# A change to a kernel

A Trainium2 kernel in Tile for eight cores. Each change is traced through the code before it is run; then its result is given, and at the end why.

## The inputs

From the reference program:

~~~python
kernel_name = 'mk_conv_seq_d2_conv_nchw96_r2_13c71b'
~~~

The reference program's inputs, by name, type and shape, before any split over the cores:

~~~text
x: bfloat16 [16, 48, 32, 32]
L0_conv_fc1_w: bfloat16 [48, 48]
L0_conv_fc1_b: bfloat16 [48]
L0_conv_fc1_s: bfloat16 [48]
L0_conv_fc1_t: bfloat16 [48]
L0_conv_ew: bfloat16 [96, 96]
L0_conv_eb: bfloat16 [96]
L0_conv_es: bfloat16 [96]
L0_conv_et: bfloat16 [96]
L0_conv_fc2_w: bfloat16 [48, 96]
L0_conv_fc2_b: bfloat16 [48]
L0_conv_fc2_s: bfloat16 [48]
L0_conv_fc2_t: bfloat16 [48]
L1_conv_w_f: bfloat16 [192, 96, 3, 3]
L1_conv_b_f: bfloat16 [192]
L1_conv_w_b: bfloat16 [192, 96, 3, 3]
L1_conv_b_b: bfloat16 [192]
L1_conv_w_proj: bfloat16 [48, 96]
L1_conv_gamma: bfloat16 [48]
L1_conv_beta: bfloat16 [48]
~~~

## The kernel

This version passes the check below.

~~~python
from contextlib import ExitStack
import numpy as np
from concourse import mybir
import concourse.bass as bass
F32 = mybir.dt.float32
BF = mybir.dt.bfloat16
U32 = mybir.dt.uint32
U16 = mybir.dt.uint16
AF = mybir.ActivationFunctionType
OP = mybir.AluOpType
AX = mybir.AxisListType
def input_shard_spec():
    return {"x": (("core_a", "core_b", "hbm"), None, None, None)}
def _consts():
    p = np.arange(128)
    eye = np.eye(128, dtype=np.float32)
    off = {}
    cols = []
    n = 0
    def put(name, a):
        nonlocal n
        off[name] = (n, n + a.shape[1])
        cols.append(a.astype(np.float32))
        n += a.shape[1]
    put("I", eye)
    put("IH", 0.5 * eye)
    put("IQ", 0.25 * eye)
    i2 = (p[:, None] % 64 == np.arange(64)[None]).astype(np.float32)
    put("NEG", -64.0 * i2)
    put("I2", i2)
    put("BO", -0.5 * (p[:, None] // 64 == p[None] // 64))
    put("MK", np.repeat((p[:, None] % 8 == np.arange(8)[None]).astype(np.float32), 64, axis=1))
    sel = np.zeros((128, 8, 128), np.float32)
    for q in range(128):
        sel[q, (q % 64) // 8, (q // 64) * 64:(q // 64) * 64 + 64] = 1
    nA = n
    put("SEL", sel.reshape(128, 1024))
    r = np.zeros((128, 2, 128), np.float32)
    r[np.arange(48), 0, np.arange(48)] = 1
    r[np.arange(48), 1, 64 + np.arange(48)] = 1
    put("R", r.reshape(128, 256))
    cb = np.concatenate(cols, 1)
    import ml_dtypes
    cb = cb.astype(ml_dtypes.bfloat16)
    cmb = ((p[:, None] % 64 == p[None] % 64) & (p[:, None] % 64 < 48)) / 16.0
    cf = np.concatenate([eye, (p % 64)[:, None], cmb], 1).astype(np.float32)
    return cb, off, cf, nA
def kernel(tc, ins, outs):
    nc = tc.nc
    out = outs[0][:, :, :, :]
    pe, act, dve, pool, sp = nc.tensor, nc.scalar, nc.vector, nc.gpsimd, nc.sync
    ET = mybir.EngineType
    cbn, off, cfn, nA = _consts()
    cbd = nc.inline_tensor(cbn, "kcb")
    cfd = nc.inline_tensor(cfn, "kcf")
    idd = [nc.dram_tensor("idx_scratch%d" % i, (2, 4096), BF) for i in range(2)]
    ins = {k: v[tuple(slice(None) for _ in v.shape)] for k, v in ins.items()}
    x = ins["x"]
    with tc.tile_pool(name="c", bufs=1) as cp, tc.tile_pool(name="w", bufs=2) as wp, \
            tc.tile_pool(name="za", bufs=2, space=bass.MemoryType.PSUM) as zap, \
            tc.tile_pool(name="zb", bufs=2, space=bass.MemoryType.PSUM) as zbp, \
            tc.tile_pool(name="pw", bufs=1, space=bass.MemoryType.PSUM) as pw_pool, \
            tc.tile_pool(name="ps", bufs=3, space=bass.MemoryType.PSUM) as pp, \
            tc.manual_schedule(engines={ET.PE, ET.Activation, ET.DVE, ET.Pool, ET.SP}):
        def ps(name):
            return pp.tile([128, 512], F32, name=name, tag="w")
        def psa(name):
            return zap.tile([128, 512], F32, name=name, tag="za")
        def psb(name):
            return zbp.tile([128, 512], F32, name=name, tag="zb")
        act.preload_act_table_set("sqrt_and_others")
        dm = cp.tile([128, 512], BF, name="dm")
        dve.memset(dm[:], 0.0)
        x2 = cp.tile([96, 2, 32, 32], BF, name="x2")
        xs = x.rearrange("b c h w -> c b (h w)")
        act.dma_start(out=x2[0:48].rearrange("c b h w -> c b (h w)"), in_=xs)
        act.dma_start(out=x2[48:96].rearrange("c b h w -> c b (h w)"), in_=xs)
        cb = cp.tile([128, cbn.shape[1]], BF, name="cb")
        fw = cp.tile([48, 48], BF, name="fw")
        cf = cp.tile([128, cfn.shape[1]], F32, name="cf")
        prm = {}
        def pcol(name, key, rows, n):
            t_ = cp.tile([128, 1], BF, name="prm_" + name)
            prm[name] = t_
            if len(rows) == 2:
                dve.memset(t_[:], 0.0)
            for r0 in rows:
                sp.dma_start(out=t_[r0:r0 + n], in_=ins[key].unsqueeze(1))
        x1 = cp.tile([128, 32, 2, 34], BF, name="x1")
        hs = cp.tile([128, 32, 2, 34], BF, name="hs")
        WX = cp.tile([128, 3, 4, 128], BF, name="WX")
        WH = cp.tile([128, 3, 4, 128], BF, name="WH")
        BT = cp.tile([128, 2, 8, 96], BF, name="BT")
        WcT = cp.tile([98, 2, 96], BF, name="WcT")
        xw = cp.tile([98, 2, 8, 2, 64], BF, name="xw")
        F = cp.tile([96, 2, 128], BF, name="F")
        PJ = cp.tile([128, 2, 128], BF, name="PJ")
        xn = cp.tile([128, 2, 8, 48], F32, name="xn")
        ysb = cp.tile([128, 4, 2, 4, 32], BF, name="ysb")
        xg = cp.tile([128, 4, 2, 4, 32], BF, name="xg")
        ally = cp.tile([128, 8, 4, 256], BF, name="ally")
        allx = cp.tile([128, 8, 1024], BF, name="allx")
        alls = cp.tile([128, 8, 2], F32, name="alls")
        wpj = cp.tile([48, 128], BF, name="wpj")
        snd = cp.tile([128, 2], F32, name="snd")
        mh = cp.tile([128, 1], F32, name="mh")
        sp.dma_start(out=fw[:], in_=ins["L0_conv_fc1_w"])
        pcol("fs", "L0_conv_fc1_s", (0,), 48)
        pcol("fb", "L0_conv_fc1_b", (0,), 48)
        pcol("ft", "L0_conv_fc1_t", (0,), 48)
        sp.dma_start(out=cb[:, 0:384], in_=cbd[:, 0:384])
        sp.dma_start(out=cf[:], in_=cfd[:])
        sp.dma_start(out=cb[:, 384:nA], in_=cbd[:, 384:nA])
        ewt = cp.tile([96, 96], BF, name="ewt")
        sp.dma_start(out=ewt[:], in_=ins["L0_conv_ew"])
        pcol("es", "L0_conv_es", (0,), 96)
        pcol("eb", "L0_conv_eb", (0,), 96)
        pcol("et", "L0_conv_et", (0,), 96)
        sp.dma_start(out=cb[:, nA:], in_=cbd[:, nA:])
        f2w = cp.tile([48, 96], BF, name="f2w")
        sp.dma_start(out=f2w[:], in_=ins["L0_conv_fc2_w"])
        pcol("s2", "L0_conv_fc2_s", (0, 64), 48)
        pcol("b2", "L0_conv_fc2_b", (0, 64), 48)
        pcol("t2", "L0_conv_fc2_t", (0, 64), 48)
        dve.memset(wpj[:], 0.0)
        sp.dma_start(out=wpj[:].rearrange("o (d c) -> o d c", d=2)[:, :, 0:48],
                     in_=ins["L1_conv_w_proj"].rearrange("o (d c) -> o d c", d=2))
        pcol("ga", "L1_conv_gamma", (0, 64), 48)
        pcol("be", "L1_conv_beta", (0, 64), 48)
        def C(name, rows=slice(None)):
            a, b = off[name]
            return cb[rows, a:b]
        def P(name, n=128):
            return prm[name][0:n]
        I = C("I")
        IF = cf[:, 0:128]
        jcol = cf[:, 128:129]
        CMB = cf[:, 129:257]
        warm = pw_pool.tile([128, 512], F32, name="warm")
        def dummy(k=1, n=208):
            for _ in range(k):
                pe.matmul(warm[:, 0:n], lhsT=dm[:, 0:128], rhs=dm[:, 0:n], start=True, stop=True)
        whl = cp.tile([96, 3, 98], BF, name="whl")
        Ts = [None] * 33
        Ts[0] = wp.tile([112, 4, 64], F32, name="T", bufs=3)
        dve.memset(whl[:, 1, 96:98], 0.0)
        dve.memset(Ts[0][:, 3], 0.0)
        dve.memset(snd[:], 0.0)
        dve.memset(mh[:], 1e-5)
        pool.memset(xw[96:98].rearrange("p a b c d -> p (a b c d)").bitcast(U32), 0x3F803F80)
        pool.memset(F[:].rearrange("p a b -> p (a b)").bitcast(U32), 0)
        pool.memset(PJ[:].rearrange("p a b -> p (a b)").bitcast(U32), 0)
        wraw = cp.tile([128, 4 * 864], BF, name="wraw")
        for d, k in enumerate(("L1_conv_w_f", "L1_conv_w_b")):
            src = ins[k].rearrange("(g o) i a b -> o g (i a b)", g=4)
            dst = wraw[:].rearrange("p (g f) -> p g f", g=4)
            pool.dma_start(out=dst[64 * d:64 * d + 48], in_=src)
        def pads(t_):
            v_ = t_[:].rearrange("p s b w -> p (s b) w")
            pool.memset(v_[0:128, :, 0:34:33], 0.0)
        dummy(k=22)
        x2v = x2[:].rearrange("c b (wr r) (wc k) -> c b wr r wc k", wr=4, wc=4)
        WR = [(0, 3), (1, 2)]
        def xwcopy(hf, w, fn):
            for b in range(2):
                o_ = xw[0:96, hf, 4 * b:4 * b + 4, w, :].rearrange("p q (r k) -> p r q k", r=8)
                fn(o_, x2v[:, b, WR[hf][w]])
        xwcopy(0, 0, dve.tensor_copy)
        xwcopy(0, 1, act.copy)
        xwcopy(1, 0, pool.tensor_copy)
        xwcopy(1, 1, pool.tensor_copy)
        pls = {}
        def lstm_mm(i):
            xh, kw = divmod(i, 3)
            pl = psa("pl")
            for g in range(4):
                o0 = g * 864 + xh * 432
                sc = ("IH" if g != 2 else "I") if xh == 0 else ("IQ" if g != 2 else "IH")
                for d in range(2):
                    r = slice(64 * d, 64 * d + 48)
                    src = wraw[r, o0:o0 + 432].rearrange("p (i k) -> p i k", k=9)[:, :, 3 + kw]
                    pe.matmul(pl[r, g * 48:g * 48 + 48], lhsT=src, rhs=C(sc)[r, 64 * d:64 * d + 48], start=True, stop=True)
            pls[i] = pl
        def lstm_ev(i):
            xh, kw = divmod(i, 3)
            Wd = (WX, WH)[xh]
            plv = pls[i][:, 0:192].rearrange("p (g o) -> p g o", g=4)
            act.copy(Wd[0:48, kw, :, 0:48], plv[0:48])
            act.copy(Wd[64:112, kw, :, 64:112], plv[64:112])
        weffb = cp.tile([48, 49], F32, name="weffb")
        dve.tensor_scalar(weffb[:, 0:48], fw[:], P("fs", 48), None, OP.mult)
        dve.tensor_scalar(weffb[:, 48:49], P("fb", 48), P("fs", 48), P("ft", 48), OP.mult, OP.add)
        whm = cp.tile([48, 98], BF, name="whm")
        dve.tensor_copy(whm[:, 0:48], weffb[:, 0:48])
        dve.tensor_copy(whm[:, 96:97], weffb[:, 48:49])
        dve.tensor_tensor(whm[:, 48:96], weffb[:, 0:48], whm[:, 0:48], OP.subtract)
        dve.tensor_tensor(whm[:, 97:98], weffb[:, 48:49], whm[:, 96:97], OP.subtract)
        pw = ps("pw")
        pe.matmul(pw[0:98, 0:48], lhsT=whm[:], rhs=I[0:48, 0:48], start=True, stop=True)
        W1T = cp.tile([98, 48], BF, name="W1T")
        act.copy(W1T[:], pw[0:98, 0:48])
        dve.memset(WX[:], 0.0)
        for d, k in enumerate(("L1_conv_b_f", "L1_conv_b_b")):
            bsrc = ins[k].rearrange("(u g o) -> u g o", u=1, g=4)
            sp.dma_start(out=WX[48:49, 1, :, 64 * d:64 * d + 48], in_=bsrc)
            sp.dma_start(out=WX[49:50, 1, 2, 64 * d:64 * d + 48], in_=bsrc[:, 2])
        def pair_ap(hf, p, k=98):
            return xw[0:k, hf, p].rearrange("p w n -> p (w n)")
        ss = cp.tile([128, 2, 8], F32, name="ss")
        mx = cp.tile([128, 2, 8], F32, name="mx")
        rn = cp.tile([128, 2, 8], F32, name="rn")
        sqv = cp.tile([128, 2, 8], F32, name="sqv")
        nods, sqs, Dqs, xnTs, Gs = [], [], [], [], [[], []]
        for hf in range(2):
            nd = ps("nd")
            ndv = nd[:, 0:384].rearrange("p (q c) -> p q c", q=8)
            for p in range(8):
                pe.matmul(ndv[:, p], lhsT=pair_ap(hf, p), rhs=W1T[:], start=(p == 0), stop=True, skip_group_check=True)
            nods.append(ndv)
        for hf in range(2):
            sq = wp.tile([128, 384], F32, name="sq")
            act.activation(sq[:], nods[hf], AF.Square)
            sqs.append(sq)
        def norms(hf):
            dve.tensor_reduce(ss[:, hf], sqs[hf][:].rearrange("p (q c) -> p q c", q=8), AX.X, OP.add)
            dve.tensor_scalar(mx[:, hf], ss[:, hf], 1e-24, None, OP.max)
            dve.tensor_scalar(sqv[:, hf], ss[:, hf], 1e24, 1.0, OP.mult, OP.min)
            act.activation(mx[:, hf], mx[:, hf], AF.Sqrt)
            Dq = wp.tile([128, 8, 64], BF, name="Dq")
            pool.tensor_tensor(Dq[:], C("I2").unsqueeze(1).to_broadcast([128, 8, 64]),
                               sqv[:, hf].unsqueeze(2).to_broadcast([128, 8, 64]), OP.mult)
            Dqs.append(Dq)
        def normalize(hf):
            dve.reciprocal(rn[:, hf], mx[:, hf])
            for j in range(2):
                q = slice(4 * j, 4 * j + 4)
                dve.tensor_tensor(xn[:, hf, q], nods[hf][:, q], rn[:, hf, q].unsqueeze(2).to_broadcast([128, 4, 48]), OP.mult)
        def transp(hf, js=(0, 1)):
            if len(xnTs) <= hf:
                xnTs.append([[wp.tile([128, 4, 64], F32, name="xnT%d%d" % (j, w)) for w in range(2)] for j in range(2)])
            xnT = xnTs[hf]
            for j in js:
                pts = [(psa, psb)[j]("pt") for w in range(2)]
                for p in range(4):
                    for w in range(2):
                        r = slice(64 * w, 64 * w + 64)
                        ptv = pts[w][:, 0:256].rearrange("p (q n) -> p q n", q=4)
                        pe.matmul(ptv[64 * w:64 * w + 48, p], lhsT=xn[r, hf, 4 * j + p, :], rhs=IF[r, r], start=True, stop=True)
                for w in range(2):
                    r = slice(64 * w, 64 * w + 48)
                    (act.copy if w == 0 or hf == 1 else dve.tensor_copy)(
                        xnT[j][w][r], pts[w][r, 0:256].rearrange("p (q n) -> p q n", q=4))
        def gram_pre(hf, j):
            G = (psb if (hf, j) == (1, 1) else ps)("G")
            Gv = G[:, 0:256].rearrange("p (q m) -> p q m", q=4)
            pe.matmul(Gv, lhsT=I, rhs=C("NEG").unsqueeze(1).to_broadcast([128, 4, 64]), start=True, stop=False, skip_group_check=True)
            Gs[hf].append(Gv)
        def gram_dq(hf, j):
            pe.matmul(Gs[hf][j], lhsT=C("BO"), rhs=Dqs[hf][:, 4 * j:4 * j + 4], start=False, stop=False, skip_group_check=True)
        def gram(hf, j):
            for p in range(4):
                for w in range(2):
                    a = xnTs[hf][j][w][64 * w:64 * w + 48, p]
                    pe.matmul(Gs[hf][j][64 * w:64 * w + 64, p], lhsT=a, rhs=a, start=False, stop=True, skip_group_check=True)
        esb = cp.tile([96, 1], F32, name="esb")
        pe1 = psa("pe1")
        eT = cp.tile([48, 3, 96], F32, name="eT")
        wc = cp.tile([96, 3, 49], F32, name="wc")
        bA = cp.tile([96, 1], F32, name="bA")
        for j in range(2):
            pe.matmul(pe1[0:48, j * 96:j * 96 + 96], lhsT=ewt[:, 48 * j:48 * j + 48], rhs=I[0:96, 0:96], start=True, stop=True)
        norms(0)
        act.copy(eT[:, 2], pe1[0:48, 0:96])
        act.copy(eT[:, 1], pe1[0:48, 96:192])
        gram_pre(0, 0)
        dummy(k=8)
        esf = cp.tile([96, 1], F32, name="esf")
        normalize(0)
        dve.tensor_tensor(eT[:, 0], eT[:, 2], eT[:, 1], OP.subtract)
        norms(1)
        pool.tensor_copy(esf[:], P("es", 96))
        pool.tensor_scalar(esb[:], P("eb", 96), P("es", 96), P("et", 96), OP.mult, OP.add)
        dummy(k=4)
        transp(0, (0,))
        transp(0, (1,))
        normalize(1)
        pe2 = psa("pe2")
        for j in range(3):
            pe.matmul(pe2[0:96, 49 * j:49 * j + 49], lhsT=eT[:, j], rhs=weffb[:], start=True, stop=True)
        gram_dq(0, 0)
        dummy(k=2)
        gram(0, 0)
        gram_pre(0, 1)
        gram_dq(0, 1)
        gram(0, 1)
        act.activation(wc[:].rearrange("p a b -> p (a b)"), pe2[0:96, 0:147], AF.Identity, scale=esf[:])
        act.preload_act_table_set("gelu_and_others")
        pool.tensor_copy(whl[:, :, 0:48], wc[:, :, 0:48])
        pool.tensor_tensor(whl[:, :, 48:96], wc[:, :, 0:48], whl[:, :, 0:48], OP.subtract)
        pool.tensor_tensor(bA[:], wc[:, 2, 48:49], esb[:], OP.add)
        for j in (0,):
            pool.tensor_copy(whl[:, j, 96:97], bA[:])
            pool.tensor_tensor(whl[:, j, 97:98], bA[:], whl[:, j, 96:97], OP.subtract)
        pool.memset(x1[32:64].rearrange("p a b c -> p (a b c)").bitcast(U32), 0x3F003F00)
        pads(x1)
        ibs, v8s, i8s = [], [], []
        OH1 = cp.tile([128, 8, 512], BF, name="OH1")
        idxB = cp.tile([128, 2, 8, 512], BF, name="idxB")
        Ds = [None, None]
        idxTs = [None, None]
        for hf in range(2):
            v8s.append(cp.tile([128, 8, 8], F32, name="v8_%d" % hf))
            i8s.append(cp.tile([128, 8, 8], U32, name="i8_%d" % hf))
        def topk(hf, p, lag=1):
            if p < 8:
                dve.max(v8s[hf][:, p], Gs[hf][p // 4][:, p % 4])
            if p >= lag:
                dve.max_index(i8s[hf][:, p - lag], v8s[hf][:, p - lag], Gs[hf][(p - lag) // 4][:, (p - lag) % 4])
        def indices(hf):
            ib = wp.tile([128, 64], BF, name="ib")
            dve.tensor_copy(ib[:], i8s[hf][:].rearrange("p a b -> p (a b)"))
            pi = (psa, ps)[hf]("pi")
            for w in range(2):
                r = slice(64 * w, 64 * w + 64)
                pe.matmul(pi[r, 0:64], lhsT=ib[r, :], rhs=I[r, r], start=True, stop=True)
            idxT = wp.tile([128, 64], BF, name="idxT")
            (dve.tensor_copy if hf == 0 else act.copy)(idxT[:], pi[:, 0:64])
            sp.dma_start(out=idd[hf][:, :].rearrange("w (q n) -> (w q) n", n=64), in_=idxT[:])
            idxTs[hf] = idxT
        def idx_bcast(hf, p0, p1):
            for w in range(2):
                srcd = idd[hf][w:w + 1, 512 * p0:512 * p1].to_broadcast([64, 512 * (p1 - p0)])
                sp.dma_start(out=idxB[64 * w:64 * w + 64, hf, p0:p1].rearrange("p a b -> p (a b)"), in_=srcd)
        def make_D(hf):
            D = wp.tile([128, 8, 64], BF, name="D")
            dve.tensor_tensor(D[:], idxTs[hf][:].unsqueeze(1).to_broadcast([128, 8, 64]),
                              C("MK").rearrange("p (a b) -> p a b", a=8), OP.mult)
            Ds[hf] = D
        pf = [None]
        def fc2_weights():
            f2s = cp.tile([48, 96], BF, name="f2s")
            pool.tensor_scalar(f2s[:], f2w[:], P("s2", 48), None, OP.mult)
            pf = psa("pf")
            pe.matmul(pf[0:96, 0:48], lhsT=f2s[:], rhs=I[0:48, 0:48], start=True, stop=True)
            act.copy(F[:, 0, 0:48], pf[0:96, 0:48])
            act.copy(F[:, 1, 64:112], pf[0:96, 0:48])
        be2 = cp.tile([112, 1], F32, name="be2")
        def proj_weights():
            pj = ps("pj")
            pe.matmul(pj[:, 0:48], lhsT=wpj[:], rhs=C("IH")[0:48, 0:48], start=True, stop=True)
            act.copy(PJ[0:48, 0, 0:48], pj[0:48, 0:48])
            act.copy(PJ[64:112, 0, 64:112], pj[64:112, 0:48])
            act.copy(PJ[0:48, 1, 64:112], pj[0:48, 0:48])
            act.copy(PJ[64:112, 1, 0:48], pj[64:112, 0:48])
        for p in range(10):
            topk(0, p, 2)
        pool.memset(WH[:].rearrange("p a b c -> p (a b c)").bitcast(U32), 0)
        pads(hs)
        pool.memset(ysb[96:128].rearrange("p a b c d -> p (a b c d)").bitcast(U32), 0)
        dummy(k=2)
        transp(1)
        pe3 = psa("pe3")
        for j in range(2):
            pe.matmul(pe3[0:98, 96 * j:96 * j + 96], lhsT=whl[:, j], rhs=I[0:96, 0:96], start=True, stop=True)
        act.copy(WcT[:], pe3[0:98, 0:192].rearrange("p (a b) -> p a b", a=2))
        for j in range(2):
            gram_pre(1, j)
            gram_dq(1, j)
            gram(1, j)
        def half_ops(hf, modes):
            ops = []
            st = {}
            def add(eng, cost, fn, *a):
                ops.append((eng, cost, fn, a))
            hm = wp.tile([96, 8, 2, 64], BF, name="hm")
            hmT = wp.tile([128, 8, 96], BF, name="hmT")
            bts = {}
            def bt_mm(q):
                pb = (psa, ps)[hf]("pbt")
                for p in range(4):
                    pe.matmul(pb[:, p * 96:p * 96 + 96], lhsT=pair_ap(hf, 4 * q + p, 96), rhs=WcT[0:96, 1], start=True, stop=True)
                bts[q] = pb
            def bt_ev(q):
                act.copy(BT[:, hf, 4 * q:4 * q + 4], bts[q][:, 0:384].rearrange("p (a b) -> p a b", a=4))
            def oh_mm(p):
                pb = (psa, ps)[hf]("pbc")
                pe.matmul(pb[:], lhsT=C("SEL")[:, 128 * p:128 * p + 128], rhs=Ds[hf][:].rearrange("p a b -> p (a b)"), start=True, stop=True)
                st["pbc", p] = pb
            def oh_ev(p):
                if modes[p] == "P":
                    OH = wp.tile([128, 512], BF, name="OH", bufs=4)
                    dve.tensor_scalar(OH[:], st["pbc", p][:], jcol, None, OP.is_equal)
                elif modes[p] == "S":
                    OH = wp.tile([128, 512], BF, name="OH", bufs=4)
                    dve.tensor_scalar(OH[:], idxB[:, hf, p], jcol, None, OP.is_equal)
                else:
                    OH = OH1[:, p]
                    pool.tensor_scalar(OH, idxB[:, hf, p], jcol, None, OP.is_equal)
                st["OH", p] = OH
            def pgv(p, h):
                if ("pg", p, h) not in st:
                    ns = 5 - h
                    st["pg", p, h] = ps("pg")[:, 0:96 * ns].rearrange("p (s o) -> p s o", s=ns)
                return st["pg", p, h]
            def a_mm(p, h):
                pe.matmul(pgv(p, h), lhsT=pair_ap(hf, p), rhs=WcT[:, 0].unsqueeze(1).to_broadcast([98, 5 - h, 96]),
                          start=(h == 0), stop=True, skip_group_check=True)
            def g_mm(p, h):
                o_ = pgv(p, h)
                for k in range(5 - h):
                    for w in range(2):
                        r = slice(64 * w, 64 * w + 64)
                        kk = 4 * h + k
                        lhs = C("I2")[r] if k == 4 else st["OH", p][r, 64 * kk:64 * kk + 64]
                        pe.matmul(o_[r, k], lhsT=lhs, rhs=BT[r, hf, p], start=(h == 1 and k == 0), stop=True, skip_group_check=True)
            def pair_mm(p):
                a_mm(p, 0)
                g_mm(p, 0)
                g_mm(p, 1)
                a_mm(p, 1)
            def gelu(p, h):
                if p % 2 == 0 and h == 0:
                    st["gl", p // 2] = wp.tile([128, 2, 9, 96], BF, name="gl")
                act.activation(st["gl", p // 2][:, p % 2, (0, 5)[h]:(5, 9)[h]], st["pg", p, h], AF.Gelu)
            def tree(p0, n, lvl):
                gl = st["gl", p0 // 2][:, p0 % 2:p0 % 2 + n]
                o_ = hmT[:, p0:p0 + n]
                if lvl == 0:
                    t1 = st["t1"] = wp.tile([128, n, 4, 96], BF, name="t1_%d" % n)
                    dve.tensor_tensor(t1[:], gl[:, :, 0:4], gl[:, :, 5:9], OP.max)
                elif lvl == 1:
                    t1 = st["t1"]
                    t2 = st["t2"] = wp.tile([128, n, 2, 96], BF, name="t2_%d" % n)
                    dve.tensor_tensor(t2[:], t1[:, :, 0:2], t1[:, :, 2:4], OP.max)
                elif lvl == 2:
                    t2 = st["t2"]
                    dve.tensor_tensor(o_, t2[:, :, 0], t2[:, :, 1], OP.max)
                else:
                    dve.tensor_tensor(o_, o_, gl[:, :, 4], OP.max)
            def hm_mm(b, p0=0, p1=4):
                st["hp", b, p0] = hp = (psb if hf == 0 else ps)("hp")
                for p in range(p0, p1):
                    pe.matmul(hp[0:96, 128 * p:128 * p + 128], lhsT=hmT[:, 4 * b + p], rhs=I, start=(p == p0), stop=True, skip_group_check=True)
            def hm_ev(b, p0=0, p1=4):
                act.copy(hm[:, 4 * b + p0:4 * b + p1], st["hp", b, p0][0:96, 128 * p0:128 * p1].rearrange("p (a w n) -> p a w n", a=p1 - p0, w=2))
            def fc2(sw, b, kk=None):
                qs = slice(4 * b, 4 * b + 4)
                for k in (range(2) if kk is None else (kk,)):
                    w = k ^ sw
                    if b == 0:
                        st["po", sw, k] = (psa if hf == 0 and sw == 0 else ps)("po")
                    o_ = st["po", sw, k][:, 256 * b:256 * b + 256].rearrange("p (q n) -> p q n", q=4)
                    pe.matmul(o_, lhsT=C("R")[0:48, 128 * k:128 * k + 128],
                              rhs=xw[0:48, hf, qs, w], start=(b == 0), stop=False, skip_group_check=True)
                    pe.matmul(o_, lhsT=F[:, k], rhs=hm[:, qs, w], start=False, stop=True, skip_group_check=True)
            def fc2_ev(sw, k, b, h=None):
                wr = WR[hf][k ^ sw]
                rows = slice(64 * k, 64 * k + 48)
                src = st["po", sw, k][rows, 256 * b:256 * b + 256].rearrange("p (q r k) -> p r q k", q=4, r=8)
                if k == 0:
                    dst = x1[rows, 8 * wr:8 * wr + 8, b, 1:33]
                else:
                    s0 = 31 - 8 * wr
                    dst = x1[rows, s0 - 7:s0 + 1, b, 1:33]
                    src = src[:, ::-1]
                dst = dst.rearrange("p r (q k) -> p r q k", q=4)
                if h is not None:
                    dst, src = dst[:, 4 * h:4 * h + 4], src[:, 4 * h:4 * h + 4]
                if k == 0:
                    act.activation(dst, src, AF.Identity, bias=be2[rows])
                else:
                    dve.tensor_scalar(dst, src, be2[rows], None, OP.add)
            return locals()
        def run(ops):
            for eng, cost, fn, a in ops:
                fn(*a)
        H0 = half_ops(0, "PPPPSSSS")
        H1 = half_ops(1, "SSSSSSSS")
        H = H0
        indices(0)
        idx_bcast(0, 4, 8)
        make_D(0)
        for q in range(2):
            H["bt_mm"](q)
            H["bt_ev"](q)
        for i in range(3):
            lstm_mm(i)
            lstm_ev(i)
        for p in (0, 1):
            H["oh_mm"](p)
        H["oh_ev"](0)
        H["oh_ev"](1)
        for p in range(10):
            topk(1, p, 2)
        indices(1)
        idx_bcast(1, 0, 8)
        H["a_mm"](0, 0)
        for p in range(8):
            H["g_mm"](p, 0)
            H["gelu"](p, 0)
            H["g_mm"](p, 1)
            H["a_mm"](p, 1)
            H["gelu"](p, 1)
            if p + 2 < 4:
                H["oh_mm"](p + 2)
            if p + 1 < 8:
                H["a_mm"](p + 1, 0)
            if p + 2 < 8:
                H["oh_ev"](p + 2)
            if p in (1, 3, 5):
                for l in range(4):
                    H["tree"](p - 1, 2, l)
            if p in (2, 3, 4):
                lstm_mm(p + 1)
                lstm_ev(p + 1)
            if p == 4:
                fc2_weights()
                dve.tensor_scalar(be2[:], P("b2", 112), P("s2", 112), P("t2", 112), OP.mult, OP.add)
            if p in (5, 6):
                H1["bt_mm"](p - 5)
                H1["bt_ev"](p - 5)
            if p == 6:
                for l in range(4):
                    H["tree"](p, 1, l)
                H["hm_mm"](0)
                H["hm_ev"](0)
            if p == 7:
                H["fc2"](0, 0)
                for k in range(2):
                    H["fc2_ev"](0, k, 0)
                for l in range(4):
                    H["tree"](p, 1, l)
                H1["oh_ev"](0)
                H1["oh_ev"](1)
                H["hm_mm"](1, 0, 3)
                H["hm_ev"](1, 0, 3)
        dummy(k=8)
        H["hm_mm"](1, 3, 4)
        H["hm_ev"](1, 3, 4)
        H["fc2"](0, 1)
        for h in range(2):
            for k in range(2):
                H["fc2_ev"](0, k, 1, h)
        peq = [[] for _ in range(40)]
        slB = [[] for _ in range(40)]
        slA = [[] for _ in range(40)]
        late = [[] for _ in range(40)]
        def H1f(name, *a):
            return lambda: H1[name](*a)
        for p in range(8):
            t = p
            peq[t] += [H1f("pair_mm", p)]
            slB[t] += [H1f("gelu", p, 0)]
            slA[t] += [H1f("gelu", p, 1)]
            if p + 2 < 8:
                slB[t] += [H1f("oh_ev", p + 2)]
            if p in (2, 4, 6):
                slA[t] += [H1f("tree", p - 2, 2, 0), H1f("tree", p - 2, 2, 1)]
                slA[t + 1] += [H1f("tree", p - 2, 2, 2), H1f("tree", p - 2, 2, 3)]
        peq[7] += [H1f("hm_mm", 0)]
        slA[7] += [H1f("hm_ev", 0)]
        for i, (Hh, k) in enumerate(((H1, 0), (H1, 1), (H0, 0), (H0, 1))):
            tt = 9 + i
            for b in range(2):
                late[tt] += [lambda Hh=Hh, k=k, b=b: Hh["fc2"](1, b, k)]
            for b in range(2):
                late[tt] += [lambda Hh=Hh, k=k, b=b: Hh["fc2_ev"](1, k, b)]
        endq = [H1f("tree", 6, 2, l) for l in range(4)]
        endq += [lambda: dummy(k=6)]
        endq += [H1f("fc2", 0, 0), H1f("fc2_ev", 0, 0, 0), H1f("fc2_ev", 0, 1, 0), H1f("hm_mm", 1), H1f("hm_ev", 1),
                 H1f("fc2", 0, 1), H1f("fc2_ev", 0, 0, 1), H1f("fc2_ev", 0, 1, 1)]
        st6 = cp.tile([112, 4, 6], F32, name="st6")
        yp = None
        yq = warm[:, 256:512]
        BW = "p (b w) -> p b w"
        GORD = "figo"
        GW = {"i": 0, "f": 1, "g": 2, "o": 3}
        za = {}
        zb = {}
        def xpart(u, part):
            if part == 0:
                za[u] = zap.tile([128, 2, 3, 64], F32, name="za", tag="za")
            elif u % 4 == 0:
                zb[u // 4] = zbp.tile([128, 8, 64], F32, name="zb", tag="zb")
            for gi in ((0, 1), (2, 3))[part]:
                if gi < 3:
                    o_ = za[u][:, :, gi]
                    st_ = gi == 0
                else:
                    o_ = zb[u // 4][:, 2 * (u % 4):2 * (u % 4) + 2]
                    st_ = u % 4 == 0
                for kw in (1, 0, 2):
                    pe.matmul(o_.rearrange("p s (b w) -> p s b w", b=2), lhsT=WX[0:112, kw, GW[GORD[gi]]],
                              rhs=x1[0:112, 2 * u:2 * u + 2, :, kw:kw + 32], start=(kw == 1 and st_), stop=False, skip_group_check=True)
        def proj(t):
            nonlocal yp
            s = t - 16
            if s % 4 == 0:
                yp = ps("yp")
            ymm(yp[:, 64 * (s % 4):64 * (s % 4) + 64], t)
        def ymm(dst, t):
            yv = dst.rearrange("p (b w) -> p b w", b=2)
            pe.matmul(yv, lhsT=PJ[0:112, 0], rhs=hs[0:112, t, :, 1:33], start=True, stop=False, skip_group_check=True)
            pe.matmul(yv, lhsT=PJ[0:112, 1], rhs=hs[0:112, 31 - t, :, 1:33], start=False, stop=True, skip_group_check=True)
        def yevac(c, d):
            src = yp[:, 0:256].rearrange("p (s b w) -> p b s w", s=4, b=2)
            if d == 0:
                act.copy(ysb[0:64, c], src[0:64])
            else:
                act.copy(ysb[64:112, c], src[64:112, :, ::-1])
        def ybn(c, bn):
            dve.bn_stats(st6[:, c], bn[0:112, 0:256])
        ccx = ExitStack()
        cc = None
        def ysend(c):
            cc.remote_dma_broadcast_einops(ally[0:64, :, c], ysb[0:64, c].rearrange("p b s w -> p (b s w)"), remote_sem=cc.sems[c], repeat="R p f -> S p R f")
            cc.remote_dma_broadcast_einops(ally[64:128, :, 3 - c], ysb[64:128, c].rearrange("p b s w -> p (b s w)"), remote_sem=cc.sems[c], repeat="R p f -> S p R f")
        TS = 8
        zf = {}
        zo2 = {}
        def xpart2(c, u, part):
            bs = slice(c, c + 1)
            if part == 0:
                zf[c, u] = (zap.tile([128, 2, 3, 32], F32, name="za", tag="za") if c == 0
                            else pp.tile([128, 2, 3, 32], F32, name="za", tag="w"))
                for kw in (1, 0, 2):
                    for gi in range(3):
                        pe.matmul(zf[c, u][:, :, gi], lhsT=WX[0:112, kw, GW[GORD[gi]]], rhs=x1[0:112, 2 * u:2 * u + 2, c, kw:kw + 32],
                                  start=(kw == 1 and gi == 0), stop=False, skip_group_check=True)
            else:
                new = u in (4, 12)
                if new:
                    zo2[c, (u - 4) // 8] = zbp.tile([128, 16, 32], F32, name="zb", tag="zb")
                o_ = zo2[c, (u - 4) // 8][:, 2 * ((u - 4) % 8):2 * ((u - 4) % 8) + 2]
                for kw in (1, 0, 2):
                    pe.matmul(o_, lhsT=WX[0:112, kw, GW["o"]], rhs=x1[0:112, 2 * u:2 * u + 2, c, kw:kw + 32],
                              start=(kw == 1 and new), stop=False, skip_group_check=True)
        def hpart(c, t):
            u = t // 2
            z = zf[c, u][:, t % 2]
            zo = zo2[c, (u - 4) // 8][:, t - 8 - 16 * ((u - 4) // 8)]
            for gi in range(4):
                for kw in range(3):
                    pe.matmul(z[:, gi] if gi < 3 else zo, lhsT=WH[0:112, kw, GW[GORD[gi]]], rhs=hs[0:112, t - 1, c, kw:kw + 32],
                              start=False, stop=(kw == 2), skip_group_check=True)
        ogs, ths = {}, {}
        uvs = {}
        def csl(c):
            return slice(32 * c, 32 * c + 32)
        def c_fig(c, t):
            act.activation(Ts[t][:, 0:3, csl(c)], zf[c, t // 2][0:112, t % 2], AF.Tanh)
        def c_og(c, t):
            u = t // 2
            ogs[c] = wp.tile([112, 32], F32, name="og%d" % c)
            act.activation(ogs[c][:], zo2[c, (u - 4) // 8][0:112, t - 8 - 16 * ((u - 4) // 8)], AF.Tanh)
        def c_uv(c, t):
            T = Ts[t]
            uvs[c] = wp.tile([112, 2, 32], F32, name="uv%d" % c)
            dve.scalar_tensor_tensor(uvs[c][:], T[:, 0:2, csl(c)], 1.0, T[:, 3:1:-1, csl(c)], OP.add, OP.mult)
        def c_c(c, t):
            if Ts[t + 1] is None:
                Ts[t + 1] = wp.tile([112, 4, 64], F32, name="T", bufs=3)
            dve.scalar_tensor_tensor(Ts[t + 1][:, 3, csl(c)], uvs[c][:, 0], 0.5, uvs[c][:, 1], OP.mult, OP.add)
        def c_th(c, t):
            ths[c] = wp.tile([112, 32], F32, name="th%d" % c)
            act.activation(ths[c][:], Ts[t + 1][:, 3, csl(c)], AF.Tanh, scale=0.5)
        def c_hs(c, t):
            dve.scalar_tensor_tensor(hs[0:112, t, c, 1:33], ogs[c][:], 1.0, ths[c][:], OP.add, OP.mult)
        def send_x():
            nonlocal cc
            pool.memset(xg[32:64].rearrange("p c b s w -> p (c b s w)").bitcast(U32), 0)
            pool.memset(xg[96:128].rearrange("p c b s w -> p (c b s w)").bitcast(U32), 0)
            for b in range(2):
                pool.tensor_copy(xg[0:48, :, b], x1[0:48, 16:32, b, 1:33].rearrange("p (c s) w -> p c s w", c=4))
                pool.tensor_copy(xg[64:112, :, b], x1[64:112, 31:15:-1, b, 1:33].rearrange("p (c s) w -> p c s w", c=4))
            cc = ccx.enter_context(tc.collective(replica_groups=[list(range(8))], shared_outs=[ally[:], allx[:], alls[:]], sems=6))
            cc.remote_dma_broadcast_einops(allx[:], xg[:].rearrange("p c b s w -> p (c b s w)"), remote_sem=cc.sems[5], repeat="R p f -> S p R f")
        xpart(0, 0)
        xpart(0, 1)
        for t in range(TS):
            z = za[t // 2][:, t % 2]
            zo = zb[t // 8][:, t % 8]
            if t > 0:
                for gi in range(4):
                    for kw in range(3):
                        pe.matmul((z[:, gi] if gi < 3 else zo).rearrange(BW, b=2), lhsT=WH[0:112, kw, GW[GORD[gi]]], rhs=hs[0:112, t - 1, :, kw:kw + 32],
                                  start=False, stop=(kw == 2), skip_group_check=True)
            u = t // 2 + 1
            if u < 4:
                xpart(u, t % 2)
            for f in peq[t]:
                f()
            T = Ts[t]
            og = wp.tile([112, 64], F32, name="og")
            act.activation(T[:, 0:3], z[0:112], AF.Tanh)
            act.activation(og[:], zo[0:112], AF.Tanh)
            uv = wp.tile([112, 2, 64], F32, name="uv")
            dve.scalar_tensor_tensor(uv[:], T[:, 0:2], 1.0, T[:, 3:1:-1], OP.add, OP.mult)
            Ts[t + 1] = wp.tile([112, 4, 64], F32, name="T", bufs=3)
            dve.scalar_tensor_tensor(Ts[t + 1][:, 3], uv[:, 0], 0.5, uv[:, 1], OP.mult, OP.add)
            for f in slB[t]:
                f()
            th = wp.tile([112, 64], F32, name="th")
            act.activation(th[:], Ts[t + 1][:, 3], AF.Tanh, scale=0.5)
            dve.scalar_tensor_tensor(hs[0:112, t, :, 1:33], og[:].rearrange(BW, b=2), 1.0, th[:].rearrange(BW, b=2), OP.add, OP.mult)
            for f in slA[t]:
                f()
            if t == 2:
                proj_weights()
        for tt in range(8, 10):
            for f in peq[tt] + slB[tt] + slA[tt]:
                f()
            peq[tt], slB[tt], slA[tt] = [], [], []
        for f in endq:
            f()
        for c in range(2):
            xpart2(c, 4, 0)
            xpart2(c, 4, 1)
        fa = [[] for _ in range(40)]
        fb = [[] for _ in range(40)]
        for t in range(20, 32, 4):
            c = (t - 20) // 4
            fb[t] += [lambda c=c: yevac(c, 0)]
            fa[t + 1] += [lambda c=c: ybn(c, yp)]
            fb[t + 1] += [lambda c=c: yevac(c, 1), lambda c=c: ysend(c)]
        for t in range(9, 13):
            fa[t] += late[t][2:3]
            fb[t] += late[t][3:]
        fb[16] += [send_x]
        for t in range(TS, 32):
            u = t // 2 + 1
            swap = u == 12 and t % 2 == 1
            hpart(0, t)
            for f in late[t][:2]:
                f()
            if u < 16 and not swap:
                xpart2(0, u, t % 2)
            dummy(k=1)
            c_fig(0, t)
            c_uv(0, t)
            if t > TS:
                c_th(1, t - 1)
                c_hs(1, t - 1)
            c_og(0, t)
            c_c(0, t)
            if swap:
                xpart2(0, u, 1)
            for f in fa[t]:
                f()
            hpart(1, t)
            if u < 16 and not swap:
                xpart2(1, u, t % 2)
            if t > 16 and not (t % 4 == 1 and t > 17):
                if t % 4 == 2 and t > 18:
                    proj(t - 2)
                proj(t - 1)
            if t > 28:
                ymm(yq[:, 64 * (t - 29):64 * (t - 29) + 64], t - 1)
            dummy(k=1)
            c_th(0, t)
            c_hs(0, t)
            c_fig(1, t)
            c_og(1, t)
            c_uv(1, t)
            c_c(1, t)
            if swap:
                xpart2(1, u, 1)
            for f in fb[t]:
                f()
        c_th(1, 31)
        c_hs(1, 31)
        proj(31)
        ymm(yq[:, 192:256], 31)
        ybn(3, yq)
        yevac(3, 0)
        yevac(3, 1)
        act.preload_act_table_set("sqrt_and_others")
        mv = cp.tile([112, 2], F32, name="mv")
        dve.bn_aggr(mv[:], st6[:])
        dve.tensor_copy(snd[0:112, 0:1], mv[:, 0:1])
        dve.scalar_tensor_tensor(snd[0:112, 1:2], mv[:, 0:1], mv[:, 0:1], mv[:, 1:2], OP.mult, OP.add)
        cc.remote_dma_broadcast_einops(alls[:], snd[:], remote_sem=cc.sems[4], repeat="R p f -> S p R f")
        ysend(3)
        cc.wait_inc(cc.sems[5], 16, acquire=[allx[:]])
        cc.wait_inc(cc.sems[4], 16, acquire=[alls[:]])
        for c in range(4):
            cc.wait_inc(cc.sems[c], 32, acquire=[ally[0:64, :, c], ally[64:128, :, 3 - c]])
        ccx.close()
        ssum = cp.tile([128, 2], F32, name="ssum")
        dve.tensor_reduce(ssum[:], alls[:].rearrange("p r f -> p f r"), AX.X, OP.add)
        pst = ps("pst")
        pe.matmul(pst[:, 0:2], lhsT=CMB, rhs=ssum[:], start=True, stop=True)
        va = cp.tile([128, 4], F32, name="va")
        sb = cp.tile([128, 2], F32, name="sb")
        dve.tensor_scalar(va[:, 1:2], pst[:, 0:1], pst[:, 0:1], pst[:, 1:2], OP.mult, OP.subtract)
        dve.tensor_scalar(va[:, 3:4], pst[:, 0:1], -1.0, P("ga"), OP.mult, OP.mult)
        act.activation(va[:, 2:3], va[:, 1:2], AF.Sqrt, scale=-1.0, bias=mh[:])
        dve.reciprocal(va[:, 2:3], va[:, 2:3])
        dve.scalar_tensor_tensor(sb[:, 1:2], va[:, 3:4], va[:, 2:3], P("be"), OP.mult, OP.add)
        dve.tensor_tensor(sb[:, 0:1], va[:, 2:3], P("ga"), OP.mult)
        ov = out.rearrange("(r b) c h w -> c r b (h w)", r=8)
        yrs, frs, yts = {}, {}, {}
        def fin_act(r):
            yrs[r] = wp.tile([112, 1024], BF, name="yr", bufs=5)
            act.activation(yrs[r][:], ally[0:112, r].rearrange("p c f -> p (c f)"), AF.Relu, scale=sb[0:112, 0:1], bias=sb[0:112, 1:2])
        def fin_dve(r):
            yt = wp.tile([112, 1024], BF, name="yt", bufs=2)
            yrs[r] = wp.tile([112, 1024], BF, name="yrd", bufs=2)
            dve.tensor_scalar(yt[:], ally[0:112, r].rearrange("p c f -> p (c f)"), sb[0:112, 0:1], sb[0:112, 1:2], OP.mult, OP.add)
            yts[r] = yt
        def fin_relu(r):
            dve.tensor_scalar(yrs[r][:], yts[r][:], 0.0, None, OP.max)
        def fin_add(r, eng):
            fr = frs.get(r // 2)
            if fr is None:
                fr = frs[r // 2] = cp.tile([112, 2, 2, 16, 32], BF, name="fr%d" % (r // 2))
            eng.tensor_tensor(fr[:, r % 2].rearrange("p b (c s) w -> p c b (s w)", c=4), yrs[r][:].rearrange("p (c b f) -> p c b f", c=4, b=2),
                              allx[0:112, r].rearrange("p (c b f) -> p c b f", c=4, b=2), OP.add)
        def fin_out(r0, n, q=sp):
            src = frs[r0 // 2][:, r0 % 2:r0 % 2 + n]
            for d in range(2):
                dst = out[2 * r0:2 * r0 + 2 * n, :, 16 - 16 * d:32 - 16 * d, :].rearrange("b c h w -> c b (h w)")
                (sp, q)[d].dma_start(out=dst, in_=src[64 * d:64 * d + 48].rearrange("p r b s w -> p (r b) (s w)"))
        fin_act(1)
        fin_act(4)
        fin_dve(0)
        fin_relu(0)
        fin_add(0, dve)
        fin_out(0, 1, act)
        fin_act(3)
        fin_dve(2)
        fin_add(1, dve)
        fin_out(1, 1, act)
        fin_act(5)
        fin_add(4, pool)
        fin_relu(2)
        fin_dve(6)
        fin_add(2, dve)
        fin_out(2, 1, act)
        fin_act(7)
        fin_add(3, dve)
        fin_out(3, 1, act)
        fin_relu(6)
        fin_add(5, dve)
        fin_out(4, 2, act)
        fin_add(6, dve)
        fin_out(6, 1, act)
        fin_add(7, dve)
        fin_out(7, 1, act)
~~~

## The check

Each version is built for the chip and then run in the instruction-level simulator with its race detector on. The run must end, and the outputs must be finite and agree with the reference within bounds. A version can fail by a data race, a semaphore race, a deadlock, NaN or inf, wrong values, a read of memory that it has not written, or a refusal by the build. The simulator fills memory that was never written with NaN and refuses most reads of bytes that still belong to an earlier tile. Tile gives a tile its slot at its first write; tiles of one tag take their slots in the order in which the code first writes them, while other ready work may be reordered; a deadlock over slots is found when the kernel is built. The race detector takes semaphore waits and drains, with what follows from them, as order. Queue order serves between TensorE's matmuls and transposes, except in the row-tile case below; on another engine it does not order a compute instruction's write after an earlier compute instruction's read, whatever the distance. It also counts as data races, when nothing orders them, two engines on one PSUM bank and 32-partition quadrant, reads included; two matmuls from different row tiles of one tiling mode into one bank and quadrant; and two Pool instructions in which different Q7 cores both read or both write the same 16 partitions, the cores being counted from each operand's start partition. A wait on an engine's compute instruction covers its earlier compute instructions. Most reads of SBUF or PSUM bytes last written under another tensor's name are refused, padding included.

## Change 1, to the kernel above

~~~diff
--- before.py
+++ after.py
@@ -79,13 +79,13 @@
         fw = cp.tile([48, 48], BF, name="fw")
         cf = cp.tile([128, cfn.shape[1]], F32, name="cf")
         prm = {}
-        def pcol(name, key, rows, n):
+        def pcol(name, key, rows, n, q=sp):
             t_ = cp.tile([128, 1], BF, name="prm_" + name)
             prm[name] = t_
             if len(rows) == 2:
                 dve.memset(t_[:], 0.0)
             for r0 in rows:
-                sp.dma_start(out=t_[r0:r0 + n], in_=ins[key].unsqueeze(1))
+                q.dma_start(out=t_[r0:r0 + n], in_=ins[key].unsqueeze(1))
         x1 = cp.tile([128, 32, 2, 34], BF, name="x1")
         hs = cp.tile([128, 32, 2, 34], BF, name="hs")
         WX = cp.tile([128, 3, 4, 128], BF, name="WX")
@@ -106,8 +106,8 @@
         mh = cp.tile([128, 1], F32, name="mh")
         sp.dma_start(out=fw[:], in_=ins["L0_conv_fc1_w"])
         pcol("fs", "L0_conv_fc1_s", (0,), 48)
-        pcol("fb", "L0_conv_fc1_b", (0,), 48)
-        pcol("ft", "L0_conv_fc1_t", (0,), 48)
+        pcol("fb", "L0_conv_fc1_b", (0,), 48, pool)
+        pcol("ft", "L0_conv_fc1_t", (0,), 48, pool)
         sp.dma_start(out=cb[:, 0:384], in_=cbd[:, 0:384])
         sp.dma_start(out=cf[:], in_=cfd[:])
         sp.dma_start(out=cb[:, 384:nA], in_=cbd[:, 384:nA])
@@ -150,11 +150,8 @@
         pool.memset(xw[96:98].rearrange("p a b c d -> p (a b c d)").bitcast(U32), 0x3F803F80)
         pool.memset(F[:].rearrange("p a b -> p (a b)").bitcast(U32), 0)
         pool.memset(PJ[:].rearrange("p a b -> p (a b)").bitcast(U32), 0)
-        wraw = cp.tile([128, 4 * 864], BF, name="wraw")
-        for d, k in enumerate(("L1_conv_w_f", "L1_conv_w_b")):
-            src = ins[k].rearrange("(g o) i a b -> o g (i a b)", g=4)
-            dst = wraw[:].rearrange("p (g f) -> p g f", g=4)
-            pool.dma_start(out=dst[64 * d:64 * d + 48], in_=src)
+        pool.memset(WX[:].rearrange("p a b c -> p (a b c)").bitcast(U32), 0)
+        pool.memset(WH[:].rearrange("p a b c -> p (a b c)").bitcast(U32), 0)
         def pads(t_):
             v_ = t_[:].rearrange("p s b w -> p (s b) w")
             pool.memset(v_[0:128, :, 0:34:33], 0.0)
@@ -169,6 +166,11 @@
         xwcopy(0, 1, act.copy)
         xwcopy(1, 0, pool.tensor_copy)
         xwcopy(1, 1, pool.tensor_copy)
+        wraw = cp.tile([128, 4 * 864], BF, name="wraw")
+        for d, k in enumerate(("L1_conv_w_f", "L1_conv_w_b")):
+            src = ins[k].rearrange("(g o) i a b -> o g (i a b)", g=4)
+            dst = wraw[:].rearrange("p (g f) -> p g f", g=4)
+            pool.dma_start(out=dst[64 * d:64 * d + 48], in_=src)
         pls = {}
         def lstm_mm(i):
             xh, kw = divmod(i, 3)
@@ -199,7 +201,6 @@
         pe.matmul(pw[0:98, 0:48], lhsT=whm[:], rhs=I[0:48, 0:48], start=True, stop=True)
         W1T = cp.tile([98, 48], BF, name="W1T")
         act.copy(W1T[:], pw[0:98, 0:48])
-        dve.memset(WX[:], 0.0)
         for d, k in enumerate(("L1_conv_b_f", "L1_conv_b_b")):
             bsrc = ins[k].rearrange("(u g o) -> u g o", u=1, g=4)
             sp.dma_start(out=WX[48:49, 1, :, 64 * d:64 * d + 48], in_=bsrc)
@@ -269,31 +270,31 @@
         bA = cp.tile([96, 1], F32, name="bA")
         for j in range(2):
             pe.matmul(pe1[0:48, j * 96:j * 96 + 96], lhsT=ewt[:, 48 * j:48 * j + 48], rhs=I[0:96, 0:96], start=True, stop=True)
-        norms(0)
+        gram_pre(0, 0)
         act.copy(eT[:, 2], pe1[0:48, 0:96])
         act.copy(eT[:, 1], pe1[0:48, 96:192])
-        gram_pre(0, 0)
-        dummy(k=8)
+        norms(0)
+        dve.tensor_tensor(eT[:, 0], eT[:, 2], eT[:, 1], OP.subtract)
+        dummy(k=10)
         esf = cp.tile([96, 1], F32, name="esf")
         normalize(0)
-        dve.tensor_tensor(eT[:, 0], eT[:, 2], eT[:, 1], OP.subtract)
         norms(1)
         pool.tensor_copy(esf[:], P("es", 96))
         pool.tensor_scalar(esb[:], P("eb", 96), P("es", 96), P("et", 96), OP.mult, OP.add)
-        dummy(k=4)
+        pe2 = psa("pe2")
+        for j in range(3):
+            pe.matmul(pe2[0:96, 49 * j:49 * j + 49], lhsT=eT[:, j], rhs=weffb[:], start=True, stop=True)
+        act.activation(wc[:].rearrange("p a b -> p (a b)"), pe2[0:96, 0:147], AF.Identity, scale=esf[:])
+        dummy(k=5)
         transp(0, (0,))
         transp(0, (1,))
         normalize(1)
-        pe2 = psa("pe2")
-        for j in range(3):
-            pe.matmul(pe2[0:96, 49 * j:49 * j + 49], lhsT=eT[:, j], rhs=weffb[:], start=True, stop=True)
+        gram_pre(0, 1)
         gram_dq(0, 0)
-        dummy(k=2)
+        gram_dq(0, 1)
+        dummy(k=3)
         gram(0, 0)
-        gram_pre(0, 1)
-        gram_dq(0, 1)
         gram(0, 1)
-        act.activation(wc[:].rearrange("p a b -> p (a b)"), pe2[0:96, 0:147], AF.Identity, scale=esf[:])
         act.preload_act_table_set("gelu_and_others")
         pool.tensor_copy(whl[:, :, 0:48], wc[:, :, 0:48])
         pool.tensor_tensor(whl[:, :, 48:96], wc[:, :, 0:48], whl[:, :, 0:48], OP.subtract)
@@ -316,13 +317,14 @@
                 dve.max(v8s[hf][:, p], Gs[hf][p // 4][:, p % 4])
             if p >= lag:
                 dve.max_index(i8s[hf][:, p - lag], v8s[hf][:, p - lag], Gs[hf][(p - lag) // 4][:, (p - lag) % 4])
-        def indices(hf):
+        def indices(hf, fill=lambda: None):
             ib = wp.tile([128, 64], BF, name="ib")
             dve.tensor_copy(ib[:], i8s[hf][:].rearrange("p a b -> p (a b)"))
             pi = (psa, ps)[hf]("pi")
             for w in range(2):
                 r = slice(64 * w, 64 * w + 64)
                 pe.matmul(pi[r, 0:64], lhsT=ib[r, :], rhs=I[r, r], start=True, stop=True)
+            fill()
             idxT = wp.tile([128, 64], BF, name="idxT")
             (dve.tensor_copy if hf == 0 else act.copy)(idxT[:], pi[:, 0:64])
             sp.dma_start(out=idd[hf][:, :].rearrange("w (q n) -> (w q) n", n=64), in_=idxT[:])
@@ -354,18 +356,19 @@
             act.copy(PJ[64:112, 1, 0:48], pj[64:112, 0:48])
         for p in range(10):
             topk(0, p, 2)
-        pool.memset(WH[:].rearrange("p a b c -> p (a b c)").bitcast(U32), 0)
         pads(hs)
         pool.memset(ysb[96:128].rearrange("p a b c d -> p (a b c d)").bitcast(U32), 0)
-        dummy(k=2)
-        transp(1)
         pe3 = psa("pe3")
         for j in range(2):
             pe.matmul(pe3[0:98, 96 * j:96 * j + 96], lhsT=whl[:, j], rhs=I[0:96, 0:96], start=True, stop=True)
         act.copy(WcT[:], pe3[0:98, 0:192].rearrange("p (a b) -> p a b", a=2))
+        dummy(k=2)
+        transp(1)
         for j in range(2):
             gram_pre(1, j)
             gram_dq(1, j)
+        dummy(k=3)
+        for j in range(2):
             gram(1, j)
         def half_ops(hf, modes):
             ops = []
@@ -477,23 +480,23 @@
         H0 = half_ops(0, "PPPPSSSS")
         H1 = half_ops(1, "SSSSSSSS")
         H = H0
-        indices(0)
-        idx_bcast(0, 4, 8)
-        make_D(0)
         for q in range(2):
             H["bt_mm"](q)
             H["bt_ev"](q)
-        for i in range(3):
+        indices(0, lambda: topk(1, 0, 2))
+        idx_bcast(0, 4, 8)
+        make_D(0)
+        topk(1, 1, 2)
+        topk(1, 2, 2)
+        for p in (0, 1):
+            H["oh_mm"](p)
+        for i in range(2):
             lstm_mm(i)
             lstm_ev(i)
-        for p in (0, 1):
-            H["oh_mm"](p)
         H["oh_ev"](0)
         H["oh_ev"](1)
-        for p in range(10):
+        for p in range(3, 10):
             topk(1, p, 2)
-        indices(1)
-        idx_bcast(1, 0, 8)
         H["a_mm"](0, 0)
         for p in range(8):
             H["g_mm"](p, 0)
@@ -510,9 +513,12 @@
             if p in (1, 3, 5):
                 for l in range(4):
                     H["tree"](p - 1, 2, l)
-            if p in (2, 3, 4):
-                lstm_mm(p + 1)
-                lstm_ev(p + 1)
+            if p == 1:
+                indices(1)
+                idx_bcast(1, 0, 8)
+            if p in (2, 3, 4, 5):
+                lstm_mm(p)
+                lstm_ev(p)
             if p == 4:
                 fc2_weights()
                 dve.tensor_scalar(be2[:], P("b2", 112), P("s2", 112), P("t2", 112), OP.mult, OP.add)
~~~

### Trace

1. Hunks in order.
 - `pcol` gains `q=sp`; "fb" and "ft" are issued from `pool`.
 - The `wraw` DMAs move behind the Pool `xwcopy` calls; Pool memsets of `WX` and `WH` take their place.
 - `dve.memset(WX[:], 0.0)` goes, as does the late Pool memset of `WH`.
 - `gram_pre(0,0)`, `norms(0)`, the `eT[:,0]` subtract, `pe2` and the `wc` activation move (tags "za" and "w"); `gram_pre(0,1)` and `gram_dq` move ahead of `gram(0,0)`.
 - `indices` gains `fill`.
 - `pe3` and `WcT` come before `transp(1)`; the two `gram(1,j)` follow both pre/dq pairs.
 - `bt_mm` and `bt_ev` precede `indices(0)`; `oh_mm(0/1)` precede `lstm_mm(0/1)`; `topk(1,*)` is split; `indices(1)` moves into p == 1; lstm steps 2..5 run at p = 2..5.

2. The Pool DMAs. `pool` is bound at the top of `kernel`, before `pcol` runs. The tiles are BF and the same copies ran on the SP queue, which per the Trainium skill's DMA page cannot cast, so no cast arises. A plain copy is also legal from Pool. `P("fb", 48)` reads rows 0:48, exactly the rows written.

3. Is every byte of `WX` and `WH` written before use? `WX` is [128,3,4,128] BF, 1536 elements or 768 U32 per partition, and the bitcast is whole. The Pool memset is traced before the bias DMAs to rows 48 and 49 and before `lstm_ev`, so it is an ordinary tracked WAW. The `WH` memset precedes `lstm_ev(3..5)`. Steps run: i = 0, 1 before the loop, then 2, 3, 4, 5 inside: all six. The first `WX` read is `xpart(0,0)` and the first `WH` read is at t = 1, both after the loop. Covered.

4. Could Pool cores clash over the new neighbours? The memsets of `WX` and `WH` start at partition 0, as do `F`, `PJ` and the xw copies. `xw[96:98]` starts at 96, so a different core writes its partitions than in the memsets of `PJ`, `WX` and `WH`; that it shares no bytes with these does not settle the question. `pads(hs)` now follows `pads(x1)`, same start, different tensors. The pair `xw[96:98]` and `PJ` stood in the kernel before the change, which passes, so Tile likely orders the new pairs with `WX` and `WH` too.

5. `wraw` is declared before `lstm_mm`, its only reader, and the name is bound when that closure runs. Rows read are 0:48 and 64:112, those filled by the DMAs.

6. "w" slots (three): pw, nd0, nd1, G00, G01, G10. G00 takes pw's slot, freed by `act.copy(W1T[:], ...)`, already traced. G01 needs a nod slot: `normalize(0)` frees nd0, and it stands before the new `gram_pre(0,1)`. G10 takes nd1's after `normalize(1)`. Each release comes before its taker.

7. "za" slots (two): pe1, pe2, pt, pt. pe2 takes the second slot. The first pt needs pe1 gone, that is the two `act.copy(eT...)`; the second needs pe2 gone, that is the `wc` activation. Is there a cycle? That activation waits for `esf` (Pool, behind both `Dq` products), which wait for `norms(1)` on DVE, behind `normalize(0)`. `normalize(0)` waits for the first Sqrt, earlier on ACT. PE's pe2 waits for `eT[:, 0]`, a DVE instruction now ahead of `normalize(0)`, whose inputs are ACT copies ahead of the Sqrt. Every edge runs backwards in the code.

8. Gram sums: each G gets `gram_pre` with start=True, then dq, then gram with start=False, in its own bank. Interleaving G00 with G01, and G10 with G11, cannot clear the other's bits because the zero region is one bank. Per-bank order is unchanged on the in-order PE.

9. `pe3`: reads `whl[:, 0:2]`, filled by Pool and by the memset of `whl[:, 1, 96:98]`. Its slot is that of the first pt, evacuated in `transp(0)`. `transp(1)` then takes the other pt's slot (a DVE copy) and pe3's (the `WcT` copy, traced just before). G11 on "zb" takes a slot freed by the copies of `transp(1)`.

10. Next "za" tiles: pbt0, pbt1, pi, pbc0, pbc1, pl0, pl1, pbc2, pbc3, pl2... pi follows `bt_ev(0)`, pbc0 follows `bt_ev(1)`, pbc1 follows the `idxT` copy. pl0 is the suspect: it needs pbc0's slot, but `oh_ev(0)` is traced after `lstm_mm(0)` and `lstm_mm(1)`. Does DVE reach `oh_ev(0)` without PE passing `lstm_mm(0)`? Ahead of it on DVE are the `idxT` copy, `make_D`, and `topk(1,0..2)`, which need G10 from `gram(1,0)`, earlier on PE. `oh_ev(0)` itself needs `oh_mm(0)`, earlier on PE. ACT's `lstm_ev(0)` merely waits, and no DVE instruction before `oh_ev(1)` needs a later ACT one. So DVE frees pbc0, then pbc1; PE stalls but goes on. No cycle.

11. `topk(1,*)`: p = 0 in `fill`, 1 and 2 after `make_D`, then 3..9: ten trips. With lag 2 the max_index calls cover 0..7, each behind its own max. `indices(1)` comes later at p = 1, so all of `i8s[1]` is written.

12. `indices(1)` at p = 1 takes a "w" tile while pg(2,0) is live. pg(1,0) and pg(1,1) have their gelus traced, so a slot is free in time. `ib` sits on DVE behind `tree(0,2,*)`, which needs gelus of p = 0 and 1, already traced. `act.copy` frees pi before pg(2,1) needs room. The first reader of `idxB[:, 1]` is `H1["oh_ev"](0)` at p = 7, after `idx_bcast(1, 0, 8)`.

13. Loop tail: pl2 takes pbc2's slot (`oh_ev(2)`, p = 0); pl3, pl4, pf and pl5 follow evacuations already traced; the two `po` tiles at p = 7 follow pf and pl5, both copied by ACT. The pbt of H1 is on "w" and evacuated at once.

14. Weighing: the arithmetic is unchanged, every moved read has its writer earlier, and no slot chain closes a loop. The riskiest new access is `lstm_mm(0)` taking pbc0's bank before `oh_ev(0)` is written in the code; `H["oh_ev"](0)` on DVE, which depends only on earlier PE work, closes it. A build deadlock there would be the first failure if the slot order were stricter than this. The forecast is a pass.

Verdict before the run: it passes the check (chance of passing: 86 in 100).

### Result

The version passed the check.

## Why change 1 passed

A near version deadlocked:

~~~text
concourse.bass_interp.DeadlockException: Deadlock detected!
Tile pt_325 (needed by I-327, InstMatmult from kernel.py::249) is waiting for a slot of tag 'za' of pool 'za' (bufs=2); all of that tag's slots are held by pe2_311, pt_324.
If the tiles on a line above must be live at the same time, raise bufs= for their tag or give some of them another tag.
Core 0, ins I-328, InstMatmult from kernel.py::249 deadlocked waiting for instruction I-327, InstMatmult from kernel.py::249 to start in instruction I-328
Core 0, ins I-329, InstMatmult from kernel.py::249 deadlocked waiting for instruction I-327, InstMatmult from kernel.py::249 to start in instruction I-329
[cut]
~~~

From that version to this one:

~~~diff
--- before.py
+++ after.py
@@ -285,4 +285,5 @@
         for j in range(3):
             pe.matmul(pe2[0:96, 49 * j:49 * j + 49], lhsT=eT[:, j], rhs=weffb[:], start=True, stop=True)
+        act.activation(wc[:].rearrange("p a b -> p (a b)"), pe2[0:96, 0:147], AF.Identity, scale=esf[:])
         dummy(k=5)
         transp(0, (0,))
@@ -295,5 +296,4 @@
         gram(0, 0)
         gram(0, 1)
-        act.activation(wc[:].rearrange("p a b -> p (a b)"), pe2[0:96, 0:147], AF.Identity, scale=esf[:])
         act.preload_act_table_set("gelu_and_others")
         pool.tensor_copy(whl[:, :, 0:48], wc[:, :, 0:48])
~~~

The tight place is tag "za" with `bufs=2`. In code order its first tiles are pe1, pe2 and the two pt of `transp(0, (0,))`. The first pt needs pe1 gone, which the two `act.copy(eT...)` give; the second needs pe2 gone, and pe2's last reader is the activation that writes `wc`. Here that activation stands before `transp(0, (0,))`, so ACT reaches it without needing any pt. Its inputs also come earlier: `esf` on Pool, and `eT[:, 0]` on DVE now ahead of `normalize(0)`.

The near version put that activation after both `gram(0, ...)`. Its message says pt_325 waits while pe2_311 and pt_324 hold the slots. The matmuls alternate w = 0 and w = 1, so PE stopped at pt_325 before pt_324 was full: the message has I-328 and I-329, from the same line, waiting for I-327. `act.copy` of pt_324 then waits for PE, and the `wc` activation, queued behind it on ACT, cannot free pe2. The message names the holders; the ACT part of the cycle is read from the code.

The rule that a tile takes a slot at its first write, in code order within a tag, is stated with the check. In the kernel before the change pe2 came after `transp(0, ...)`, so no pt of that call waited on it; the pt of `transp(1)` came after the `wc` activation.

The trace in hindsight. The forecast was right. Step 7 decided it: it named "the second needs pe2 gone, that is the `wc` activation" and followed the edges back through `esf`, `norms(1)` and `eT[:, 0]`. The near version's message confirms that pe2 and the first pt are what hold the two slots. 

Step 14 ranked pl0 against pbc0 as the riskiest access, whereas the near run shows that the pe2 slot broke once one line moved. The pass settles the open doubt of step 10, that pl0's wait for `oh_ev(0)` closes no cycle, and shows that the slots of step 9 close none either; it does not show which slot each tile took. No step leaned on left-out lines. Nothing here was run on a chip.

To carry over. When a PSUM tile is allocated earlier in a two-slot tag, check that its last reader is issued on its engine before any instruction that waits, directly or through matmuls queued behind that tile's first write, for the tile that takes its slot.
